# First full version of a five-layer graph network on one core: node normalisation and MLP, edge MLP with row gathers and one-hot windowed aggregation, a conditional pass for distant edges, and a residual output

A Trainium2 kernel in raw Bass, reviewed for correctness before it was run.

## The reference

~~~python
import numpy as np
import jax
import jax.numpy as jnp
def _softmax(x, axis=-1):
    return jax.nn.softmax(x, axis=axis)
def _gelu(x):
    return jax.nn.gelu(x, approximate=True)
def _silu(x):
    return jax.nn.silu(x)
def _sigmoid(x):
    return jax.nn.sigmoid(x)
def _layernorm(x, axis=-1, eps=1e-05):
    m = jnp.mean(x, axis=axis, keepdims=True)
    v = jnp.var(x, axis=axis, keepdims=True)
    return (x - m) / jnp.sqrt(v + eps)
def _scatter_add(tgt, idx, src, axis=0):
    return tgt.at[idx].add(src)
def _segment_sum(src, seg, n):
    return jax.ops.segment_sum(src, seg, n)
kernel_name = 'mk_gnn_preln_d1_gnn_r8_6ca9d3'
def setup_inputs(seed: int=0):
    np.random.seed(seed)
    _w = jnp.asarray
    def _rec_inputs():
        import jax
        import jax.numpy as jnp
        _gk = jax.random.key(seed)
        x = -0.000202 + 1 * jax.random.normal(jax.random.fold_in(_gk, 1), (12500, 64), jnp.float32)
        src = jax.random.randint(jax.random.fold_in(_gk, 2), (200000,), 0, 12500, jnp.int32)
        dst = jnp.minimum((12500 * jax.random.uniform(jax.random.fold_in(_gk, 3), (200000,)) ** 2.0).astype(jnp.int32), 99999)
        _o = jnp.argsort(dst, stable=True)
        src = src[_o]
        dst = dst[_o]
        edge_attr_32 = 0.000196303 + 1.00016 * jax.random.normal(jax.random.fold_in(_gk, 11), (200000, 32), jnp.float32)
        return (x, src, dst, edge_attr_32)
    x, src, dst, edge_attr_32 = _rec_inputs()
    def _L0_gnn_setup():
        import jax, jax.numpy as jnp
        import numpy as np
        N, D, E, ED, L = (12500, 64, 100000, 32, 5)
        LN_EPS = 1e-05
        def _leaky(x):
            return jax.nn.leaky_relu(x, negative_slope=0.1)
        key = jax.random.key(seed)
        ks = jax.random.split(key, 16)
        s = 0.05
        return {'x': jax.random.normal(ks[0], (N, D), dtype=jnp.float32), 'edge_index': jax.random.randint(ks[1], (2, E), 0, N, dtype=jnp.int64), 'edge_attr': jax.random.normal(ks[2], (E, ED), dtype=jnp.float32), 'W1': jax.random.normal(ks[3], (L, D, 2 * D), dtype=jnp.float32) * s, 'b1': jnp.zeros((L, 2 * D), dtype=jnp.float32), 'W2': jax.random.normal(ks[4], (L, 2 * D, D), dtype=jnp.float32) * s, 'b2': jnp.zeros((L, D), dtype=jnp.float32), 'We1': jax.random.normal(ks[5], (L, ED, D), dtype=jnp.float32) * s, 'be1': jnp.zeros((L, D), dtype=jnp.float32), 'We2': jax.random.normal(ks[6], (L, D, D), dtype=jnp.float32) * s, 'be2': jnp.zeros((L, D), dtype=jnp.float32), 'res_w': jnp.ones((L,), dtype=jnp.float32), 'dot_scale': jnp.ones((L,), dtype=jnp.float32), 'ln_g': jnp.ones((L, D), dtype=jnp.float32), 'ln_b': jnp.zeros((L, D), dtype=jnp.float32)}
    _L0_gnn_all = _L0_gnn_setup()
    _L0_gnn_in = {k: v for k, v in _L0_gnn_all.items() if k in ('W1', 'b1', 'W2', 'b2', 'We1', 'be1', 'We2', 'be2', 'res_w', 'dot_scale', 'ln_g', 'ln_b')}
    del _L0_gnn_all
    return {'x': x, 'src': src, 'dst': dst, 'edge_attr_32': edge_attr_32, 'L0_gnn_W1': _L0_gnn_in['W1'], 'L0_gnn_b1': _L0_gnn_in['b1'], 'L0_gnn_W2': _L0_gnn_in['W2'], 'L0_gnn_b2': _L0_gnn_in['b2'], 'L0_gnn_We1': _L0_gnn_in['We1'], 'L0_gnn_be1': _L0_gnn_in['be1'], 'L0_gnn_We2': _L0_gnn_in['We2'], 'L0_gnn_be2': _L0_gnn_in['be2'], 'L0_gnn_res_w': _L0_gnn_in['res_w'], 'L0_gnn_dot_scale': _L0_gnn_in['dot_scale'], 'L0_gnn_ln_g': _L0_gnn_in['ln_g'], 'L0_gnn_ln_b': _L0_gnn_in['ln_b']}
def reference(x, src, dst, edge_attr_32, L0_gnn_W1, L0_gnn_b1, L0_gnn_W2, L0_gnn_b2, L0_gnn_We1, L0_gnn_be1, L0_gnn_We2, L0_gnn_be2, L0_gnn_res_w, L0_gnn_dot_scale, L0_gnn_ln_g, L0_gnn_ln_b):
    import jax
    import jax.numpy as jnp
    def _L0_gnn_ref(x, edge_index, edge_attr, W1, b1, W2, b2, We1, be1, We2, be2, res_w, dot_scale, ln_g, ln_b):
        import jax, jax.numpy as jnp
        import numpy as np
        N, D, E, ED, L = (12500, 64, 100000, 32, 5)
        LN_EPS = 1e-05
        def _leaky(x):
            return jax.nn.leaky_relu(x, negative_slope=0.1)
        src, dst = (edge_index[0], edge_index[1])
        n = x.shape[0]
        for l in range(W1.shape[0]):
            h = _leaky(x @ W1[l] + b1[l]) @ W2[l] + b2[l]
            e = _leaky(edge_attr @ We1[l] + be1[l]) @ We2[l] + be2[l]
            msg = h[src] * e * dot_scale[l]
            agg = jax.ops.segment_sum(msg, dst, num_segments=n)
            out = x + agg * res_w[l]
            mu = jnp.mean(out, axis=-1, keepdims=True)
            var = jnp.mean(jnp.square(out - mu), axis=-1, keepdims=True)
            x = (out - mu) * jax.lax.rsqrt(var + LN_EPS) * ln_g[l] + ln_b[l]
        return x
    edge_index = jnp.stack([src, dst])
    h = jnp.maximum(_layernorm(x, axis=-1), 0.0)
    x = x + _L0_gnn_ref(h, edge_index, edge_attr_32, L0_gnn_W1, L0_gnn_b1, L0_gnn_W2, L0_gnn_b2, L0_gnn_We1, L0_gnn_be1, L0_gnn_We2, L0_gnn_be2, L0_gnn_res_w, L0_gnn_dot_scale, L0_gnn_ln_g, L0_gnn_ln_b)
    return x
_drawn_inputs = setup_inputs
def setup_inputs(seed=0):
    import zlib
    import numpy as np
    out = dict(_drawn_inputs(seed))
    spreads = {'L0_gnn_b1': (0.0, 0.1),
     'L0_gnn_b2': (0.0, 0.1),
     'L0_gnn_be1': (0.0, 0.1),
     'L0_gnn_be2': (0.0, 0.1),
     'L0_gnn_res_w': (1.0, 0.2),
     'L0_gnn_dot_scale': (1.0, 0.2),
     'L0_gnn_ln_g': (1.0, 0.2),
     'L0_gnn_ln_b': (0.0, 0.1)}
    factors = {}
    for name, (base, spread) in spreads.items():
        noise = np.random.default_rng([zlib.crc32(name.encode()), seed]).standard_normal(out[name].shape)
        drawn = base * np.exp(spread * noise) if base else spread * noise
        out[name] = jnp.asarray(drawn.astype(out[name].dtype))
    for name, factor in factors.items():
        out[name] = (out[name] * factor).astype(out[name].dtype)
    return out
~~~

## The kernel

A first version; none has passed the check yet.

The kernel keeps the node state transposed in SBUF for all five layers, so layer norm becomes a centering matmul and a block-averaging matmul, and the node MLP writes its rows to DRAM for gathering. Edges are sorted by destination, so each run of 512 edges is multiplied by its gathered rows and reduced by a one-hot matmul into a 128-column window that is added to the state. Edges outside their window are counted on the chip, and a slower full-width pass runs only if there are any. Every engine runs its own register loops, and semaphore counts derived from layer, tile and group order all the work.

~~~python
from contextlib import ExitStack
import concourse.bass as bass
from concourse import mybir
F32 = mybir.dt.float32
I32 = mybir.dt.int32
ALU = mybir.AluOpType
ACT = mybir.ActivationFunctionType
P = 128
TILE = 128
HALF = 512
GROUP = 1024
TPG = GROUP // TILE
TPH = HALF // TILE
RING = 4
WIN = 128
SUB = 4
TN = 448
ROWS = TN // SUB
SLOPE = 0.1
EPS = 1e-5
def sizes(n_nodes, n_edges):
    tiles = -(-n_nodes // (2 * TN))
    tiles += tiles % 2
    tiles = max(tiles, 4)
    groups = -(-n_edges // (GROUP * RING)) * RING
    return tiles, 2 * TN * tiles, groups
def build(nc, a, N, D, E, ED, L):
    NT, NPAD, NG = sizes(N, E)
    NHALF = NPAD // 2
    NPAIR = NT // 2
    IT = NG // RING
    H = 2 * D
    FW = NPAD // TN
    assert D == 64 and ED == 32 and IT > 1
    assert max(IT * L * 16 * TPG, NG * L * FW, NG * L * 32) < 2 ** 15
    h_rows = nc.dram_tensor("h_rows", (NPAD, D), F32, kind="Internal").ap()
    with ExitStack() as ctx:
        def sb(name, shape, dt=F32):
            return ctx.enter_context(nc.sbuf_tensor(name, shape, dt))
        def bank(name):
            return ctx.enter_context(nc.psum_tensor(name, [P, 512], F32))
        def sem(name):
            return ctx.enter_context(nc.semaphore(name))
        state = sb("state", [D, NPAD + WIN])
        x_packed = sb("x_packed", [P, NHALF])
        rel = sb("rel", [P, NG * TPG])
        far = sb("far", [P, NG * TPG])
        start_i = sb("start_i", [P, NG * 2], I32)
        column_i = sb("column_i", [P, TN], I32)
        column = sb("column", [P, TN])
        far_count = sb("far_count", [1, 1], I32)
        center = sb("center", [D, 3 * D])
        spread = sb("spread", [P, P])
        ones = sb("ones", [P, 1])
        eps = sb("eps", [P, 1])
        warm = sb("warm", [P, 1])
        far_sum = sb("far_sum", [P, 1])
        node_w = sb("node_w", [P, H + 2 * D + 1])
        ln_w = sb("ln_w", [P, 2])
        edge_w = sb("edge_w", [P, 2 * P + D + 3])
        scale = sb("scale", [P, 1])
        w2s = sb("w2s", [P, P])
        b2s = sb("b2s", [P, D])
        src = sb("src", [P, RING, TPG], I32)
        attr = sb("attr", [2 * ED, RING, HALF])
        rows = sb("rows", [P, RING, TPG * D])
        hid_sum = sb("hid_sum", [P, 2, HALF])
        hidden = sb("hidden", [P, 2, HALF])
        e_rows = sb("e_rows", [P, TPG * D])
        pick = sb("pick", [P, TPG, WIN])
        msg = sb("msg", [P, TPG * D])
        far_src = sb("far_src", [P, TPG], I32)
        far_attr = sb("far_attr", [2 * ED, HALF])
        far_rows = sb("far_rows", [P, TPG * D])
        far_rel = sb("far_rel", [P, TPG])
        far_pick = sb("far_pick", [P, TPG, TN])
        square = sb("square", [P, TN])
        std = sb("std", [P, TN])
        rstd = sb("rstd", [P, TN])
        normed = sb("normed", [P, TN])
        y_sum = sb("y_sum", [P, 2, TN])
        y_act = sb("y_act", [P, 2, TN])
        h_out = sb("h_out", [ROWS, 2, 2 * SUB * D])
        final = sb("final", [P, 2, TN])
        banks = [bank(f"bank{i}") for i in range(8)]
        cent_ps = e_ps = banks[0:2]
        y_ps = hid_ps = banks[2:4]
        h_ps = banks[4:6]
        var_ps = far_ps = banks[6]
        win_ps = [banks[7], banks[4]]
        x_landed, state_landed, start_landed, dst_landed = (
            sem("x_landed"), sem("state_landed"), sem("start_landed"), sem("dst_landed"))
        filled, consts_ready, column_ready, eps_ready, table_ready = (
            sem("filled"), sem("consts_ready"), sem("column_ready"), sem("eps_ready"), sem("table_ready"))
        prep, counted, totalled, flag_ready = sem("prep"), sem("counted"), sem("totalled"), sem("flag_ready")
        node_w_landed, ln_landed, edge_w_landed = sem("node_w_landed"), sem("ln_landed"), sem("edge_w_landed")
        scale_ready, w2s_ready = sem("scale_ready"), sem("w2s_ready")
        hid_biased, far_hid_biased = sem("hid_biased"), sem("far_hid_biased")
        src_landed = [sem(f"src_landed{u}") for u in range(RING)]
        attr_landed = [sem(f"attr_landed{u}") for u in range(RING)]
        rows_landed = [sem(f"rows_landed{u}") for u in range(RING)]
        hid_ready, hid_acted, e_ready, e_biased, msg_ready, win_ready, added = (
            sem("hid_ready"), sem("hid_acted"), sem("e_ready"), sem("e_biased"), sem("msg_ready"),
            sem("win_ready"), sem("added"))
        far_src_landed, far_attr_landed = sem("far_src_landed"), sem("far_attr_landed")
        far_rows_landed = [sem(f"far_rows_landed{u}") for u in range(4)]
        far_hid_ready, far_hid_acted, far_e_ready, far_e_biased = (
            sem("far_hid_ready"), sem("far_hid_acted"), sem("far_e_ready"), sem("far_e_biased"))
        far_rel_ready, far_picked, far_win_ready, far_added = (
            sem("far_rel_ready"), sem("far_picked"), sem("far_win_ready"), sem("far_added"))
        cent_ready, square_ready, var_ready, std_ready, rstd_ready, norm_ready, low_ready, high_ready = (
            sem("cent_ready"), sem("square_ready"), sem("var_ready"), sem("std_ready"),
            sem("rstd_ready"), sem("norm_ready"), sem("low_ready"), sem("high_ready"))
        y_biased = sem("y_biased")
        y_ready, y_acted, h_ready, h_biased = sem("y_ready"), sem("y_acted"), sem("h_ready"), sem("h_biased")
        h_stored = [sem(f"h_stored{u}") for u in range(2)]
        affine_ready, final_ready = sem("affine_ready"), sem("final_ready")
        out_stored = [sem(f"out_stored{u}") for u in range(2)]
        block = ctx.enter_context(nc.Block())
        ds = bass.ds
        NC = NG * TPG
        assert 2 * NC + 2 * NG <= TPG * TN
        far_pick_flat = far_pick[:, :, :].rearrange("p t w -> p (t w)")
        def scratch(n):
            return far_pick_flat[:, n * NC:(n + 1) * NC]
        def low(t):
            return state[:, ds(t * TN, TN)]
        def high(t):
            return state[:, ds(t * TN + NHALF, TN)]
        def one(table, n):
            return table[ds(n, 1)].rearrange("a p c -> (a p) c")
        def rounds(eng, node, edges, last):
            node(0, True)
            if L > 1:
                with eng.Fori(0, L - 1) as l:
                    edges(l, False)
                    node(l + 1, False)
            edges(L - 1, True)
            last()
        def node_tiles(eng, norm, both, mlp):
            norm(0, 0)
            for j in range(2):
                both(j, j, None)
            if NPAIR > 2:
                with eng.Fori(1, NPAIR - 1) as i:
                    for j in range(2):
                        both(2 * i + j, j, i)
            both(NT - 2, 0, NPAIR - 1)
            mlp(NT - 1, 1, NPAIR - 1)
        def last_tiles(eng, tile):
            for j in range(2):
                tile(j, j, None)
            with eng.Fori(1, NPAIR) as i:
                for j in range(2):
                    tile(2 * i + j, j, i)
        def edge_groups(eng, group):
            with eng.Fori(0, IT) as i:
                for u in range(RING):
                    group(i, u)
        def if_far(eng, body):
            eng.wait_ge(flag_ready, 1)
            count = eng.value_load(far_count[0:1, 0:1], min_val=0, max_val=NG * GROUP)
            with eng.If(count > 0):
                body()
        @block.sync
        def _(sp):
            sp.dma_start(state[:, 0:NPAD], a["x_t"]).then_inc(state_landed, 16)
            sp.dma_start(node_w[:, :], one(a["node_pack"], 0)).then_inc(node_w_landed, 16)
            sp.dma_start(edge_w[:, :], one(a["edge_pack"], 0)).then_inc(edge_w_landed, 16)
            sp.dma_start(start_i[:, :], a["starts"].to_broadcast((P, 2 * NG))).then_inc(start_landed, 16)
            sp.dma_start(scratch(0).bitcast(I32), a["dst_tiles"]).then_inc(dst_landed, 16)
            def load(g, u):
                sp.dma_start(src[:, u, :], one(a["src_tiles"], g)).then_inc(src_landed[u], 16)
                sp.dma_start(attr[:, u, :], one(a["attr_t"], g)).then_inc(attr_landed[u], 16)
            for u in range(RING):
                load(u, u)
            sp.dma_start(x_packed[0:D, :], a["x_t"][:, 0:NHALF]).then_inc(x_landed, 16)
            sp.dma_start(x_packed[D:P, :], a["x_t"][:, NHALF:NPAD]).then_inc(x_landed, 16)
            def node(k, first):
                with sp.Fori(0, NPAIR) as i:
                    for j in range(2):
                        t = 2 * i + j
                        sp.wait_ge(h_biased, k * NT + t + 1)
                        for side in range(2):
                            to = h_rows[ds(t * TN + side * NHALF, TN), :]
                            sp.dma_start(to.rearrange("(p s) f -> p (s f)", s=SUB),
                                         h_out[:, j, side * SUB * D:(side + 1) * SUB * D]
                                         ).then_inc(h_stored[j], 16)
            def far_pass(l):
                with sp.Fori(0, NG) as g:
                    sp.wait_ge(far_added, (l * NG + g) * FW + 1)
                    sp.dma_start(far_src[:, :], one(a["src_tiles"], g)).then_inc(far_src_landed, 16)
                    sp.dma_start(far_attr[:, :], one(a["attr_t"], g)).then_inc(far_attr_landed, 16)
                sp.wait_ge(far_added, (l + 1) * NG * FW + 1)
            def edges(l, last):
                sp.dma_start(ln_w[:, :], one(a["ln_pack"], l)).then_inc(ln_landed, 16)
                if not last:
                    sp.dma_start(node_w[:, :], one(a["node_pack"], l + 1)).then_inc(node_w_landed, 16)
                with sp.Fori(0, IT - 1) as i:
                    for u in range(RING):
                        sp.wait_ge(msg_ready, l * NG + i * RING + u + 1)
                        load(i * RING + RING + u, u)
                if not last:
                    for u in range(RING):
                        sp.wait_ge(msg_ready, l * NG + NG - RING + u + 1)
                        load(u, u)
                    sp.wait_ge(added, 2 * NG * (l + 1) + 1)
                if_far(sp, lambda: far_pass(l))
                if not last:
                    sp.dma_start(edge_w[:, :], one(a["edge_pack"], l + 1)).then_inc(edge_w_landed, 16)
            def last():
                with sp.Fori(0, NPAIR) as i:
                    for j in range(2):
                        sp.wait_ge(final_ready, 2 * i + j + 1)
                        sp.dma_start(a["y"][:, ds((2 * i + j) * TN, TN)], final[:, j, :]
                                     ).then_inc(out_stored[j], 16)
            rounds(sp, node, edges, last)
            for j in range(2):
                sp.wait_ge(out_stored[j], 16 * NPAIR)
        @block.gpsimd
        def _(pool):
            pool.iota(column_i[:, :], pattern=[[1, TN]], base=0, channel_multiplier=0).then_inc(column_ready, 1)
            pool.wait_ge(filled, 7)
            for c in (0, 2):
                part = center[:, c * D:(c + 1) * D]
                pool.affine_select(out=part, in_=part, compare_op=ALU.not_equal, fill=1.0 - 1.0 / D,
                                   base=0, pattern=[[-1, D]], channel_multiplier=1).then_inc(consts_ready, 1)
            def gathers(index, to, landed):
                for j in range(TPH):
                    for side in range(2):
                        t, at = side * TPH + j, (2 * j + side) * D
                        pool.indirect_dma_start(
                            to[:, at:at + D], None, h_rows,
                            bass.IndirectOffsetOnAxis(ap=index[:, t:t + 1], axis=0)).then_inc(landed(t), 16)
            def far_pass(l):
                with pool.Fori(0, NG) as g:
                    pool.wait_ge(far_src_landed, 16 * (l * NG + g + 1))
                    pool.wait_ge(filled, 7)
                    gathers(far_src, far_rows, lambda t: far_rows_landed[t % 4])
            def edges(l, last):
                for j in range(2):
                    pool.wait_ge(h_stored[j], 32 * NPAIR * (l + 1))
                def group(i, u):
                    pool.wait_ge(src_landed[u], 16 * (l * IT + i + 1))
                    pool.wait_ge(filled, 7)
                    gathers(src[:, u, :], rows[:, u, :], lambda t: rows_landed[u])
                edge_groups(pool, group)
                if_far(pool, lambda: far_pass(l))
            rounds(pool, lambda k, first: None, edges, lambda: None)
        @block.tensor
        def _(pe):
            def centered(t, j):
                pe.matmul(cent_ps[j][:, 0:TN], center[:, 0:P], low(t), start=True, stop=False)
                pe.matmul(cent_ps[j][:, 0:TN], center[:, D:3 * D], high(t), start=False, stop=True
                          ).then_inc(cent_ready, 1)
            def variance(q):
                pe.wait_ge(square_ready, q + 1)
                pe.matmul(var_ps[:, 0:TN], spread[:, :], square[:, :], start=True, stop=True
                          ).then_inc(var_ready, 1)
            def node(k, first):
                if first:
                    pe.wait_ge(consts_ready, 2)
                    pe.wait_ge(state_landed, 16)
                pe.wait_ge(node_w_landed, 16 * (k + 1))
                def norm(t, j):
                    centered(t, j)
                    variance(k * NT + t)
                def y(q, t):
                    pe.wait_ge(low_ready, q + 1)
                    pe.matmul(y_ps[0][:, 0:TN], node_w[0:D, 0:H], low(t), start=True, stop=True).then_inc(y_ready, 1)
                    pe.wait_ge(high_ready, q + 1)
                    pe.matmul(y_ps[1][:, 0:TN], node_w[0:D, 0:H], high(t), start=True, stop=True).then_inc(y_ready, 1)
                def h(q, j):
                    for side in range(2):
                        pe.wait_ge(y_acted, 2 * q + side + 1)
                        for s in range(SUB):
                            at = (side * SUB + s) * D
                            mm = pe.matmul(h_ps[j][0:ROWS, at:at + D], y_act[:, side, s:TN:SUB],
                                           node_w[:, H:H + D], start=True, stop=True)
                    mm.then_inc(h_ready, 1)
                def both(t, j, i):
                    centered(t + 1, 1 - j)
                    y(k * NT + t, t)
                    variance(k * NT + t + 1)
                    h(k * NT + t, j)
                def mlp(t, j, i):
                    y(k * NT + t, t)
                    h(k * NT + t, j)
                node_tiles(pe, norm, both, mlp)
                if first:
                    pe.wait_ge(counted, 1)
                    pe.matmul(win_ps[0][0:1, 0:1], far_sum[:, :], ones[:, :], start=True, stop=True
                              ).then_inc(totalled, 1)
            def edge_hidden(attributes, v):
                return pe.matmul(hid_ps[v][:, :], edge_w[0:2 * ED, 0:P], attributes, start=True, stop=True)
            def edge_out(v):
                for j in range(TPH):
                    mm = pe.matmul(e_ps[v][:, j * P:(j + 1) * P], hidden[:, v, j * TILE:(j + 1) * TILE],
                                   w2s[:, :], start=True, stop=True)
                return mm
            def far_pass(l):
                with pe.Fori(0, NG) as g:
                    n = l * NG + g
                    pe.wait_ge(far_attr_landed, 16 * (n + 1))
                    edge_hidden(far_attr[:, :], 0).then_inc(far_hid_ready, 1)
                    pe.wait_ge(far_hid_acted, n + 1)
                    edge_out(0).then_inc(far_e_ready, 1)
                    with pe.Fori(0, FW) as w:
                        pe.wait_ge(far_picked, n * FW + w + 1)
                        for t in range(TPG):
                            at = (2 * (t % TPH) + t // TPH) * D
                            mm = pe.matmul(far_ps[0:D, 0:TN], msg[:, at:at + D], far_pick[:, t, :],
                                           start=(t == 0), stop=(t == TPG - 1))
                        mm.then_inc(far_win_ready, 1)
                pe.wait_ge(far_added, (l + 1) * NG * FW + 1)
            def edges(l, last):
                pe.wait_ge(edge_w_landed, 16 * (l + 1))
                pe.wait_ge(w2s_ready, 2 * (l + 1))
                pe.wait_ge(h_biased, (l + 1) * NT)
                def group(i, u):
                    n, v = l * NG + i * RING + u, u % 2
                    pe.wait_ge(attr_landed[u], 16 * (l * IT + i + 1))
                    edge_hidden(attr[:, u, :], v).then_inc(hid_ready, 1)
                    pe.wait_ge(hid_acted, n + 1)
                    edge_out(v).then_inc(e_ready, 1)
                    pe.wait_ge(msg_ready, n + 1)
                    for side in range(2):
                        for j in range(TPH):
                            at = (2 * j + side) * D
                            mm = pe.matmul(win_ps[side][0:D, 0:WIN], msg[:, at:at + D],
                                           pick[:, side * TPH + j, :], start=(j == 0), stop=(j == TPH - 1))
                        mm.then_inc(win_ready, 1)
                edge_groups(pe, group)
                pe.wait_ge(added, 2 * NG * (l + 1) + 1)
                if_far(pe, lambda: far_pass(l))
            def last():
                def tile(t, j, i):
                    centered(t, j)
                    variance(L * NT + t)
                last_tiles(pe, tile)
            rounds(pe, node, edges, last)
        @block.scalar
        def _(act):
            act.wait_ge(eps_ready, 1)
            act.activation(warm[:, :], eps[:, :], ACT.Sqrt).then_inc(table_ready, 1)
            def squared(q, j):
                act.wait_ge(cent_ready, q + 1)
                act.activation(square[:, :], cent_ps[j][:, 0:TN], ACT.Square).then_inc(square_ready, 1)
            def root(q):
                act.wait_ge(var_ready, q + 1)
                act.activation(std[:, :], var_ps[:, 0:TN], ACT.Sqrt, bias=eps[:, :]).then_inc(std_ready, 1)
            def node(k, first):
                if not first:
                    act.wait_ge(ln_landed, 16 * k)
                def affine(q, t):
                    act.wait_ge(norm_ready, q + 1)
                    if first:
                        act.activation(high(t), normed[D:P, :], ACT.Relu).then_inc(high_ready, 1)
                    else:
                        act.activation(high(t), normed[D:P, :], ACT.Identity, scale=ln_w[D:P, 0:1],
                                       bias=ln_w[D:P, 1:2]).then_inc(high_ready, 1)
                def biased(q):
                    for side in range(2):
                        act.wait_ge(y_ready, 2 * q + side + 1)
                        act.activation(y_sum[:, side, :], y_ps[side][:, 0:TN], ACT.Identity,
                                       bias=node_w[:, H + 2 * D:H + 2 * D + 1]).then_inc(y_biased, 1)
                def norm(t, j):
                    squared(k * NT + t, j)
                    root(k * NT + t)
                    affine(k * NT + t, t)
                def both(t, j, i):
                    squared(k * NT + t + 1, 1 - j)
                    biased(k * NT + t)
                    root(k * NT + t + 1)
                    affine(k * NT + t + 1, t + 1)
                node_tiles(act, norm, both, lambda t, j, i: biased(k * NT + t))
            def hidden_biased(v):
                return act.activation(hid_sum[:, v, :], hid_ps[v][:, :], ACT.Identity,
                                      bias=edge_w[:, 2 * P + D:2 * P + D + 1])
            def far_pass(l):
                with act.Fori(0, NG) as g:
                    act.wait_ge(far_hid_ready, l * NG + g + 1)
                    hidden_biased(0).then_inc(far_hid_biased, 1)
            def edges(l, last):
                def group(i, u):
                    act.wait_ge(hid_ready, l * NG + i * RING + u + 1)
                    hidden_biased(u % 2).then_inc(hid_biased, 1)
                edge_groups(act, group)
                if_far(act, lambda: far_pass(l))
            def last():
                act.wait_ge(ln_landed, 16 * L)
                def tile(t, j, i):
                    q = L * NT + t
                    squared(q, j)
                    root(q)
                    act.wait_ge(norm_ready, q + 1)
                    if i is not None:
                        act.wait_ge(out_stored[j], 16 * i)
                    act.activation(final[:, j, :], normed[:, :], ACT.Identity, scale=ln_w[:, 0:1],
                                   bias=ln_w[:, 1:2]).then_inc(affine_ready, 1)
                last_tiles(act, tile)
            rounds(act, node, edges, last)
        @block.vector
        def _(dve):
            dve.memset(eps[:, :], EPS).then_inc(eps_ready, 1)
            dve.memset(state[:, NPAD:NPAD + WIN], 0.0).then_inc(added, 1)
            dve.memset(ones[:, :], 1.0).then_inc(far_added, 1)
            dve.memset(center[:, D:2 * D], 0.0).then_inc(filled, 1)
            for c in (0, 2):
                dve.memset(center[:, c * D:(c + 1) * D], -1.0 / D).then_inc(filled, 1)
            for r in range(2):
                for c in range(2):
                    dve.memset(spread[r * D:(r + 1) * D, c * D:(c + 1) * D], 1.0 / D if r == c else 0.0
                                ).then_inc(filled, 1)
            dve.wait_ge(column_ready, 1)
            dve.tensor_copy(column[:, :], column_i[:, :]).then_inc(column_ready, 1)
            def place_edges():
                inside, upper, start_f = scratch(0), scratch(1), far_pick_flat[:, 2 * NC:2 * NC + 2 * NG]
                def prepared(instruction, n):
                    instruction.then_inc(prep, 1)
                    dve.wait_ge(prep, n)
                dve.wait_ge(dst_landed, 16)
                prepared(dve.tensor_copy(far[:, :], scratch(0).bitcast(I32)), 1)
                dve.wait_ge(start_landed, 16)
                prepared(dve.tensor_copy(start_f, start_i[:, :]), 2)
                prepared(dve.tensor_tensor(rel[:, :].rearrange("p (h j) -> p h j", j=TPH),
                                           far[:, :].rearrange("p (h j) -> p h j", j=TPH),
                                           start_f.unsqueeze(2).to_broadcast((P, 2 * NG, TPH)), ALU.subtract), 3)
                prepared(dve.tensor_single_scalar(inside, rel[:, :], 0.0, ALU.is_ge), 4)
                prepared(dve.scalar_tensor_tensor(upper, rel[:, :], float(WIN), inside, ALU.is_lt, ALU.mult), 5)
                prepared(dve.scalar_tensor_tensor(inside, far[:, :], 1.0, upper, ALU.add, ALU.mult), 6)
                prepared(dve.tensor_tensor(far[:, :], far[:, :], inside, ALU.subtract), 7)
                prepared(dve.tensor_single_scalar(inside, far[:, :], 0.0, ALU.is_ge), 8)
                prepared(dve.scalar_tensor_tensor(upper, far[:, :], float(N), inside, ALU.is_lt, ALU.mult), 9)
                dve.reduce_sum(far_sum[:, :], upper, axis=mybir.AxisListType.X).then_inc(counted, 1)
                dve.wait_ge(totalled, 1)
                dve.tensor_copy(far_count[:, :], win_ps[0][0:1, 0:1]).then_inc(flag_ready, 1)
            def leaky(out, y):
                return dve.scalar_tensor_tensor(out, y, SLOPE, y, ALU.mult, ALU.max)
            def normalize(q, j):
                dve.wait_ge(std_ready, q + 1)
                dve.reciprocal(rstd[:, :], std[:, :]).then_inc(rstd_ready, 1)
                dve.wait_ge(rstd_ready, q + 1)
                dve.tensor_tensor(normed[:, :], cent_ps[j][:, 0:TN], rstd[:, :], ALU.mult).then_inc(norm_ready, 1)
            def node(k, first):
                if not first:
                    dve.wait_ge(ln_landed, 16 * k)
                def norm(t, j):
                    q = k * NT + t
                    normalize(q, j)
                    dve.wait_ge(norm_ready, q + 1)
                    if first:
                        dve.tensor_single_scalar(low(t), normed[0:D, :], 0.0, ALU.max).then_inc(low_ready, 1)
                    else:
                        dve.tensor_scalar(low(t), normed[0:D, :], ln_w[0:D, 0:1], ln_w[0:D, 1:2],
                                          ALU.mult, ALU.add).then_inc(low_ready, 1)
                def biased(t, j, i):
                    dve.wait_ge(h_ready, k * NT + t + 1)
                    if i is not None:
                        dve.wait_ge(h_stored[j], 32 * (k * NPAIR + i))
                    dve.tensor_tensor(h_out[:, j, :].rearrange("p (s f) -> p s f", f=D),
                                      h_ps[j][0:ROWS, :].rearrange("p (s f) -> p s f", f=D),
                                      node_w[0:ROWS, H + D:H + 2 * D].unsqueeze(1).to_broadcast((ROWS, 2 * SUB, D)),
                                      ALU.add).then_inc(h_biased, 1)
                def mlp(t, j, i):
                    for side in range(2):
                        dve.wait_ge(y_biased, 2 * (k * NT + t) + side + 1)
                        leaky(y_act[:, side, :], y_sum[:, side, :]).then_inc(y_acted, 1)
                    biased(t, j, i)
                def both(t, j, i):
                    norm(t + 1, 1 - j)
                    mlp(t, j, i)
                node_tiles(dve, norm, both, mlp)
                if first:
                    place_edges()
            def edge_biased(v):
                return dve.tensor_tensor(e_rows[:, :].rearrange("p (t f) -> p t f", f=D),
                                         e_ps[v][:, :].rearrange("p (t f) -> p t f", f=D),
                                         b2s[:, :].unsqueeze(1).to_broadcast((P, TPG, D)), ALU.add)
            def one_hot(out, width, where):
                return dve.tensor_tensor(out, column[:, 0:width].unsqueeze(1).to_broadcast((P, TPG, width)),
                                         where.unsqueeze(2).to_broadcast((P, TPG, width)), ALU.is_equal)
            def far_pass(l):
                with dve.Fori(0, NG) as g:
                    n = l * NG + g
                    dve.tensor_copy(far_rel[:, :], far[:, ds(g * TPG, TPG)]).then_inc(far_rel_ready, 1)
                    dve.wait_ge(far_hid_biased, n + 1)
                    leaky(hidden[:, 0, :], hid_sum[:, 0, :]).then_inc(far_hid_acted, 1)
                    dve.wait_ge(far_e_ready, n + 1)
                    edge_biased(0).then_inc(far_e_biased, 1)
                    dve.wait_ge(far_e_biased, n + 1)
                    for t in range(4):
                        dve.wait_ge(far_rows_landed[t], 32 * (n + 1))
                    dve.tensor_tensor(msg[:, :], far_rows[:, :], e_rows[:, :], ALU.mult)
                    with dve.Fori(0, FW) as w:
                        m = n * FW + w
                        dve.wait_ge(far_rel_ready, n * (FW + 1) + w + 1)
                        one_hot(far_pick[:, :, :], TN, far_rel[:, :]).then_inc(far_picked, 1)
                        dve.tensor_scalar_add(far_rel[:, :], far_rel[:, :], -float(TN)).then_inc(far_rel_ready, 1)
                        dve.wait_ge(far_win_ready, m + 1)
                        dve.wait_ge(far_added, m + 1)
                        dve.tensor_tensor(state[:, ds(w * TN, TN)], state[:, ds(w * TN, TN)],
                                          far_ps[0:D, 0:TN], ALU.add).then_inc(far_added, 1)
            def edges(l, last):
                dve.wait_ge(edge_w_landed, 16 * (l + 1))
                dve.tensor_tensor(scale[:, :], edge_w[:, 2 * P + D + 1:2 * P + D + 2],
                                  edge_w[:, 2 * P + D + 2:2 * P + D + 3], ALU.mult).then_inc(scale_ready, 1)
                dve.wait_ge(scale_ready, l + 1)
                dve.tensor_scalar_mul(w2s[:, :], edge_w[:, P:2 * P], scale[:, :]).then_inc(w2s_ready, 1)
                dve.tensor_scalar_mul(b2s[:, :], edge_w[:, 2 * P:2 * P + D], scale[:, :]).then_inc(w2s_ready, 1)
                dve.wait_ge(w2s_ready, 2 * (l + 1))
                def group(i, u):
                    n = l * NG + i * RING + u
                    g = i * RING + u
                    starts = [dve.value_load(start_i[0:1, ds(2 * g + side, 1)], min_val=0, max_val=NPAD)
                              for side in range(2)]
                    dve.wait_ge(hid_biased, n + 1)
                    leaky(hidden[:, u % 2, :], hid_sum[:, u % 2, :]).then_inc(hid_acted, 1)
                    one_hot(pick[:, :, :], WIN, rel[:, ds(g * TPG, TPG)])
                    dve.wait_ge(e_ready, n + 1)
                    edge_biased(u % 2).then_inc(e_biased, 1)
                    dve.wait_ge(e_biased, n + 1)
                    dve.wait_ge(rows_landed[u], 16 * TPG * (l * IT + i + 1))
                    dve.tensor_tensor(msg[:, :], rows[:, u, :], e_rows[:, :], ALU.mult).then_inc(msg_ready, 1)
                    for side in range(2):
                        dve.wait_ge(win_ready, 2 * n + side + 1)
                        dve.wait_ge(added, 2 * n + side + 1)
                        window = state[:, ds(starts[side], WIN)]
                        dve.tensor_tensor(window, window, win_ps[side][0:D, 0:WIN],
                                          ALU.add).then_inc(added, 1)
                edge_groups(dve, group)
                if_far(dve, lambda: far_pass(l))
            def last():
                dve.wait_ge(x_landed, 32)
                def tile(t, j, i):
                    normalize(L * NT + t, j)
                    dve.wait_ge(affine_ready, t + 1)
                    dve.tensor_tensor(final[:, j, :], final[:, j, :], x_packed[:, ds(t * TN, TN)],
                                      ALU.add).then_inc(final_ready, 1)
                last_tiles(dve, tile)
            dve.wait_ge(column_ready, 2)
            rounds(dve, node, edges, last)
    return nc
def kernel(x, src, dst, edge_attr_32, L0_gnn_W1, L0_gnn_b1, L0_gnn_W2, L0_gnn_b2, L0_gnn_We1, L0_gnn_be1,
           L0_gnn_We2, L0_gnn_be2, L0_gnn_res_w, L0_gnn_dot_scale, L0_gnn_ln_g, L0_gnn_ln_b):
    import numpy as np
    import concourse.bacc as bacc
    from concourse.bass_utils import run_bass_kernel_spmd
    x, src, dst, attr, W1, b1, W2, b2, We1, be1, We2, be2, res, dot, g, b = (
        np.asarray(v) for v in (x, src, dst, edge_attr_32, L0_gnn_W1, L0_gnn_b1, L0_gnn_W2, L0_gnn_b2,
                                L0_gnn_We1, L0_gnn_be1, L0_gnn_We2, L0_gnn_be2, L0_gnn_res_w,
                                L0_gnn_dot_scale, L0_gnn_ln_g, L0_gnn_ln_b))
    (N, D), (E, ED), L = x.shape, attr.shape, W1.shape[0]
    NT, NPAD, NG = sizes(N, E)
    pad = NG * GROUP - E
    x_t = np.ascontiguousarray(np.pad(x, ((0, NPAD - N), (0, 0))).T)
    src_tiles = np.ascontiguousarray(np.pad(src, (0, pad)).reshape(NG, TPG, TILE).transpose(0, 2, 1))
    dst_all = np.pad(dst, (0, pad), constant_values=NPAD)
    dst_tiles = np.ascontiguousarray(dst_all.reshape(NG * TPG, TILE).T)
    starts = np.ascontiguousarray(dst_all.reshape(NG * 2, HALF)[:, 0][None, :])
    attr_t = np.ascontiguousarray(
        np.pad(attr, ((0, pad), (0, 0))).reshape(NG, 2, HALF, ED).transpose(0, 1, 3, 2).reshape(NG, 2 * ED, HALF))
    def on_rows(v):
        return np.broadcast_to(v[:, None, :], (L, P, v.shape[1]))
    def down(v):
        return np.concatenate([v, v], 1)[:, :, None]
    w1 = np.concatenate([W1, np.zeros_like(W1)], 1)
    node_pack = np.ascontiguousarray(np.concatenate([w1, W2, on_rows(b2), b1[:, :, None]], 2))
    we1 = np.zeros((L, P, P), x.dtype)
    we1[:, 0:ED, 0:D] = We1
    we1[:, ED:2 * ED, D:P] = We1
    we2 = np.zeros((L, P, P), x.dtype)
    we2[:, 0:D, 0:D] = We2
    we2[:, D:P, D:P] = We2
    edge_pack = np.ascontiguousarray(np.concatenate(
        [we1, we2, on_rows(be2), down(be1), on_rows(dot[:, None]), on_rows(res[:, None])], 2))
    ln_pack = np.ascontiguousarray(np.concatenate([down(g), down(b)], 2))
    arrays = dict(x_t=x_t, src_tiles=src_tiles, dst_tiles=dst_tiles, starts=starts, attr_t=attr_t,
                  node_pack=node_pack, edge_pack=edge_pack, ln_pack=ln_pack)
    nc = bacc.Bacc("TRN2", target_bir_lowering=False, num_devices=1)
    aps = {n: nc.dram_tensor(n, v.shape, mybir.dt.from_np(v.dtype), kind="ExternalInput").ap()
           for n, v in arrays.items()}
    aps["y"] = nc.dram_tensor("y", (P, NPAD // 2), F32, kind="ExternalOutput").ap()
    build(nc, aps, N, D, E, ED, L)
    y = run_bass_kernel_spmd(nc, [arrays], core_ids=[0]).results[0]["y"]
    return np.ascontiguousarray(y.reshape(2, D, NPAD // 2).transpose(0, 2, 1).reshape(NPAD, D)[0:N])
~~~

## The check

The check is the build for the chip, then a run in the instruction-level simulator with its race detector on. The run must end, and the outputs must be finite and agree with the reference within bounds. The ways it can end:

A. it passes
B. a data race: two accesses to the same memory (SBUF, PSUM or DRAM) that nothing orders, a PSUM bank conflict among them
C. a semaphore race: a wait that different increments can meet, or an increment or clear that is not ordered with a wait and can change what the wait sees
D. deadlock or hang: instructions wait on each other for ever, whether the build finds the cycle, the simulator stops, or the run times out
E. NaN or inf turns up in an output or on the way
F. wrong values: finite, but they differ from the reference by more than the check allows
G. a read of memory that was never written or still holds another tile's data, or an access out of bounds
H. the build refuses the kernel: no space, an operand or instruction that the hardware rules do not allow, or a check of the builder such as low-precision accumulation
I. the chip stops the program with an error

## The review, before the run

Sizes: NT=14, NPAD=12544, NHALF=6272, NPAIR=7, NG=196, IT=49, FW=28. SBUF use is about 171 KB per partition. PSUM is exactly eight banks. There are 72 semaphores. The largest count is `rows_landed` at 49·5·128 = 31360, inside the asserted 2^15. Scratch needs 3528 of 3584 columns.

**Shared PSUM banks.**
- `cent_ps`/`e_ps`: PE rewrites a centering bank for tile t+1 only after `y` of t-1 waited `low_ready`, which follows DVE's read. The edge phase hands the banks back through `pe.wait_ge(added, 2 * NG * (l + 1) + 1)`; `added` starts at 1, so the count is exact.
- `y_ps`/`hid_ps`: ACT's reads end before `y_acted` or `hid_acted`, and PE waits on both.
- `var_ps`: `variance` of q+1 follows `y` of q, hence `low_ready`, hence ACT's root. In `last`, ACT waits `norm_ready` before the next square.
- Bank 4 is both `h_ps[0]` and `win_ps[1]`. PE waits `h_biased` before the edges and `added` before the next node phase.
- The next group's `win_ps` write relies on `msg_ready` following the previous window add in DVE order. That holds because DVE is a strict FIFO and increments on completion.
- Each accumulation group is closed before another `start=True` reaches its bank. The packed `start=True` matmuls never accumulate, so the per-bank clearing in the Trainium skill's PSUM page does no harm.

**SBUF reuse.**
- `normed`: the next write waits `std_ready`. ACT's root comes after `biased`, which needs PE's `y`, which waited `low_ready` and `high_ready`.
- `square`, `std`, `y_sum`, `y_act`, `hid_sum` and `hidden` each close through a similar chain.
- `pick` and `msg`: DVE waits both `win_ready` counts before rewriting them.
- `src`, `attr` and `rows`: SP reloads after `msg_ready`, which follows the full gather wait. Layer l, trip i expects l·49+i+1 loads; each layer issues 48+1 after the first four, except the last, which issues 48.
- `h_out`: a pair i≥1 waits 32·(k·7+i). The first pair of a later layer is covered by Pool's `h_stored` wait, then the gathers, then DVE's `rows_landed`.
- `node_w`, `ln_w` and `edge_w` are reloaded only after the last `h_biased` or `added`.
- `final`: ACT waits `16 * i` on `out_stored[j]`.

**Semaphores.** `h_stored`, `rows_landed` and `x_landed` take several DMAs each, but every wait asks for the full outstanding total and the next generation cannot start earlier. This respects the Trainium skill's DMA page on partial counts. `column_ready` has two incrementers in a forced order.

**Deadlock.** In `both`, PE runs centering t+1, `y` t, variance t+1, then `h` t. ACT and DVE consume in a compatible order. In the edge loop each wait points to an earlier step of the same group or of an earlier one, or to the start-up work.

**Same-engine hazards.** Reciprocal, normalisation, `e_rows`, `scale`, `b2s` and the window adds all wait for their producer. `place_edges` waits after every step before the reduction, then for PE's total.

**Layout and values.** Slot `(2*j+side)*D` agrees in the gather, `edge_out` and the window matmul. Packed columns 320, 321 and 322 are be1, dot and res. `s:TN:SUB` matches `"(p s) f -> p (s f)"`. Padding has dst 12544; its window ends exactly at NPAD+128, which is allocated and zeroed. Pad edges are not counted as far: inside their window their `far` value becomes -1, which `is_ge` 0 rejects, and `is_lt N` would reject any outside it.

At the sparse end there are about 8 edges per node, so 512 edges span about 64 nodes. The far count should be 0 and that pass should be skipped on every engine. Its semaphores are used only inside it. All `h_rows`, weights and index tiles are written before use; eps keeps zero padding columns finite.

**Least trusted place.** The DVE `group` body deserves the least trust. It has eight `value_load`s per loop body from a dynamic address, register-valued waits and dynamic windows, so it depends on builder support and register allocation. It also depends on in-order completion to publish `pick` and free `win_ps`. No line shows either failing.

A 0.60, B 0.11, C 0.05, D 0.06, E 0.01, F 0.05, G 0.02, H 0.09, I 0.01

Forecast: A

## The result

The version passed the check.

## Why

The pass is one run of the program on one input. What follows is read from the code; the result agrees with it but does not test each wait separately.

**Window adds.** Destinations are sorted and drawn as 12500·u². About 200000·√(1/12500) ≈ 1789 edges therefore go to node 0, and the first four runs of 512 should start at node 0 and share the same window. Each add reads and writes `state`, so `dve.wait_ge(added, 2 * n + side + 1)` makes it wait for the previous one. The count works because the memset of the tail supplies the first increment. Without that wait, an add could read columns the previous add had not finished writing, which is a race and could lose sums.

**The state tail.** The padded edge count is 200704. Run 390 holds 320 real edges and 192 pads, and run 391 is all pads. Its start is 12544, so its window is columns 12544 to 12671, which is exactly the `WIN` tail of `state`. The memset there prevents an unwritten read. Leaving out the tail would put this window out of bounds.

**Ring reuse.** SP reloads a slot only after `sp.wait_ge(msg_ready, l * NG + i * RING + u + 1)`. DVE raises `msg_ready` with the multiply that follows `dve.wait_ge(rows_landed[u], 16 * TPG * (l * IT + i + 1))`. All eight gathers have then finished with the indices, and the rows have been read. A reload tied to `e_biased` would come too early, because DVE waits for the gathers only after that point.

**`pick`, `msg` and the window banks.** `one_hot(pick[:, :, :], ...)` carries no increment. PE sees it through `msg_ready`, raised by a later DVE instruction. In the other direction, both `win_ready` waits precede the next group's writes. The window banks are free again because the next `msg_ready` comes after both adds in DVE order.

**Node pipeline.** ACT runs `squared(t+1)`, `biased(t)`, `root(t+1)`, `affine(t+1)`. So `std_ready` for t+1 implies that the y banks of t were read and that ACT has finished with the old `normed`. PE's next `y` waits `low_ready`, which DVE raises only after that `std_ready`. ACT reads a centering bank before DVE does, with `std_ready` between them, so the two never read it at once.

**Stores of h.** Each parity gets two DMAs per pair, which is 32 per pair, and `32 * (k * NPAIR + i)` counts exactly the earlier pairs. The first pair of a later layer has no wait of its own. It is covered because Pool waited for all stores of the layer before gathering, and DVE waited for the gathers.

**Values.** `dot_scale` and `res_w` are both linear in the message, so folding them into `w2s` and `b2s` is exact up to rounding. The slot `(2 * j + side) * D` is the same in the gather and the window matmul, and it matches the column order that `edge_out` produces. A padded node column is zero before the first normalisation, and eps keeps its reciprocal finite.

**Not settled.** `far_count` is not printed. The sparsest runs span about 64 nodes against a window of 128, so the count should be zero and the body of every `far_pass` not run. If so, its correctness is untested here. Nor does the run show which waits are redundant; several orders are implied twice.

## On a chip

A run on a chip is not shown. The Trainium skill's VectorE page reports that consecutive Vector instructions can read stale data where no semaphore stands between them. The code puts waits on such reads in the path that should run, but it publishes `pick` and frees the window banks through a later instruction's increment, and only the simulator has exercised that. The timing of the eight gathers per group and the far pass on hardware also remain open: not run.

## The review in hindsight

The forecast was right. The deciding step was following each shared bank and ring slot to the increment that frees it, with real counts: `added` starting at 1, 48+1 reloads of each slot per layer (48 in the last), and 32 per pair on `h_stored`. It also closed the first pair of a later layer, where `i is None` skips the wait, through Pool's wait and `rows_landed`.

It rightly named the DVE `group` body as least trusted, since dynamic windows, register-valued waits and the unsignalled `pick` meet there. The build and the simulator run showed no fault there.

At least one sentence is inexact. "Its semaphores are used only inside it" overlooks `dve.memset(ones[:, :], 1.0).then_inc(far_added, 1)`, which raises `far_added` before any far pass. This is harmless: the waits inside the pass include that +1, and no wait outside it uses the semaphore.

The review estimated the far count as zero from edge density, which is sound for this input. It did not then say that a pass would leave the far path's own arithmetic and ordering untested.

## What to carry to other kernels

In a kernel that reuses slots and banks across engines, find for each reuse the increment that proves the last reader finished, and work the count through the first trip, the last trip and the layer boundary. Where a wait is skipped on a first trip, look for another chain that covers it before calling it a race. For read-modify-write windows placed by data, check whether neighbours can overlap and whether each add waits for the previous one. When a branch depends on the data, estimate whether the test input takes it; a pass shows no more of a body that was not run than that it could be built.
